# A change to a kernel

A Trainium2 kernel in raw Bass. Each change is traced through the code before it is run; then its result is given, and at the end why.

## The inputs

From the reference program:

~~~python
kernel_name = 'mk_flamingo_gated_d4_seqx_r8_97fbf6'
~~~

The reference program's inputs, by name, type and shape:

~~~text
x: float32 [2, 512, 128]
ctx_1024: float32 [2, 77, 128]
mask_1x1xSxS2_bk1: bool [1, 1, 512, 77]
mask_BxSx1_ik1: int32 [2, 512, 1]
g_xattn: float32 [4]
g_ffn: float32 [4]
L0_xattn_Wq: float32 [128, 128]
L0_xattn_Wk: float32 [128, 128]
L0_xattn_Wv: float32 [128, 128]
L0_xattn_Wp: float32 [128, 128]
L0_xattn_bp: float32 [128]
L0_xattn_lq1: float32 [4]
L0_xattn_lk1: float32 [4]
L0_xattn_lq2: float32 [4]
L0_xattn_lk2: float32 [4]
L0_xattn_subln_w: float32 [8]
L0_ffn_router_w: float32 [128, 8]
L0_ffn_w1: float32 [8, 128, 512]
L0_ffn_w2: float32 [8, 512, 128]
L1_xattn_Wq: float32 [128, 128]
L1_xattn_bq: float32 [128]
L1_xattn_Wk: float32 [128, 128]
L1_xattn_bk: float32 [128]
L1_xattn_Wv: float32 [128, 128]
L1_xattn_bv: float32 [128]
L1_xattn_Wo: float32 [128, 128]
L1_xattn_bo: float32 [128]
L1_ffn_W_r: float32 [128, 128]
L1_ffn_W_k: float32 [128, 128]
L1_ffn_W_v: float32 [128, 128]
L1_ffn_mu_r: float32 [128]
L1_ffn_mu_k: float32 [128]
L2_xattn_Wq: float32 [128, 128]
L2_xattn_bq: float32 [128]
L2_xattn_Wk: float32 [128, 128]
L2_xattn_bk: float32 [128]
L2_xattn_Wv: float32 [128, 128]
L2_xattn_bv: float32 [128]
L2_xattn_Wo: float32 [128, 128]
L2_xattn_bo: float32 [128]
L2_ffn_router_w: float32 [8, 128]
L2_ffn_router_bias: float32 [8]
L2_ffn_sw1: float32 [128, 256]
L2_ffn_sw3: float32 [128, 256]
L2_ffn_sw2: float32 [256, 128]
L2_ffn_ew1: float32 [8, 128, 128]
L2_ffn_ew2: float32 [8, 128, 128]
L3_xattn_Wq: float32 [128, 128]
L3_xattn_bq: float32 [128]
L3_xattn_Wk: float32 [128, 128]
L3_xattn_bk: float32 [128]
L3_xattn_Wv: float32 [128, 128]
L3_xattn_bv: float32 [128]
L3_xattn_Wo: float32 [128, 128]
L3_xattn_bo: float32 [128]
L3_ffn_mosa_router_w: float32 [128, 8]
L3_ffn_mosa_wqkv: float32 [128, 8, 192]
L3_ffn_mosa_wo: float32 [512, 128]
L3_ffn_dense_wqkv: float32 [128, 8, 192]
L3_ffn_dense_wo: float32 [512, 128]
~~~

## The kernel

This version passes the check below. Parts that the changes do not touch are left out, as marked.

~~~python
from contextlib import ExitStack
import numpy as np
import concourse.bass as bass
from concourse import mybir
F32 = mybir.dt.float32
I32 = mybir.dt.int32
U8 = mybir.dt.uint8
ALU = mybir.AluOpType
ACT = mybir.ActivationFunctionType
AX = mybir.AxisListType
D = 128
B = 2
# ... lines 13 to 27 left out
for _c in ATTN:
    _c["rows"] = _c["nh"] * SK
    _c["chunks"] = [(c, min(128, _c["rows"] - c)) for c in range(0, _c["rows"], 128)]
# ... lines 31 to 41 left out
for _b in range(B):
    SPARSE += [(_b, s) for s in ("gather", "angles", "turn0", "swapped", "qk", "v", "turn1", "scores", "turn2",
# ... lines 44 to 57 left out
def signals(c):
    units = B * c["nsub"]
    parts = units * len(c["chunks"])
    first = B if c["layer"] == 0 else 0
    return dict(q_zeroed=1, keys=1, k_placed=1, values=B, v_placed=B, query=B if c["layer"] == 0 else units, q_placed=units,
                k_built=units, scores=units * TB, left=len(pool_tiles(c)) * units,
                max_taken=len(pool_tiles(c)) * units, diffs=(TB - len(pool_tiles(c))) * units,
                pool_diffs=len(pool_tiles(c)) * units, exps=units * TB,
                turned_keys=parts, even=units * ((len(c["chunks"]) + 1) // 2), odd=units * (len(c["chunks"]) // 2),
                weighed=units, o_taken=units,
# ... lines 68 to 73 left out
def copied(a, u, j):
    c, side = ATTN[a], "odd" if j % 2 else "even"
    per = (len(c["chunks"]) + 1 - j % 2) // 2
# ... lines 77 to 80 left out
def columns(*widths):
# ... lines 82 to 85 left out
    out["_"] = at
# ... lines 87 to 96 left out
def constants():
    c = np.zeros((128, CONST["_"]), np.float32)
# ... lines 99 to 122 left out
    d = np.zeros((128, CONST3["_"]), np.float32)
# ... lines 124 to 138 left out
def build(nc, A, out):
    with ExitStack() as ctx:
# ... lines 141 to 148 left out
        cst = sb("cst", [128, CONST["_"]])
        cst3 = sb("cst3", [128, CONST3["_"]])
        cols = sb("cols", [128, COLS["_"]])
        rows = sb("rows", [1, ROWS["_"]])
# ... lines 153 to 164 left out
        wlate = sb("wlate", [128, 3 * 512 + 512])
# ... lines 166 to 271 left out
        lot = {name: n for n, group in enumerate(loads) for name, _ in group}
        @block.sync
        def _(sp):
# ... lines 275 to 302 left out
        def _(pe):
# ... lines 304 to 320 left out
                                               rstd[:, b, t:t + 1].to_broadcast([128, 128]), ident)
                last.then_inc(S("ln_bcast"), 1)
            def layernorm(i):
                for part in (ln_centre, ln_variance, ln_spread):
                    for b in range(B):
                        part(i, b)
            def context(a, w, vbias):
                c = ATTN[a]
                nsub, qd, chunks = c["nsub"], c["qd"], c["chunks"]
                s_ = lambda n: S("at_" + n)
                arrived(pe, *(["ctx", "wa0"] if a == 0 else [f"wa{c['layer']}"]))
                for s in range(nsub):
                    last = mm(PS[0:qd, KBANK[a] + s // 2, (s % 2) * 154:(s % 2) * 154 + 154], w[:, 1, s * qd:(s + 1) * qd],
                              ctxr[:, :, 0:SK])
                if vbias:
                    last = mm(PS[:, KBANK[a], 400:401], w[:, 3, :], V(vbias))
                last.then_inc(s_("keys"), 1)
                for b in range(B):
                    if b == 1 and a == 0:
                        pe.wait_ge(s_("v_placed"), 1)
                    for j, (c0, m) in enumerate(chunks):
                        o = PS[0:m, VBANK[a][b] + j // 4, (j % 4) * 128:(j % 4) * 128 + 128]
                        last = mm(o, ctxr[:, b, c0:c0 + m], w[:, 2, :])
                    last.then_inc(s_("values"), 1)
            def attention(a, i, w):
                c = ATTN[a]
                nsub, nh, qd = c["nsub"], c["nh"], c["qd"]
                chunks = c["chunks"]
                s_ = lambda n: S("at_" + n)
                if a == 0:
                    for b in range(B):
                        ln_centre(0, b)
                    context(0, w, None)
                    for part in (ln_variance, ln_spread):
                        for b in range(B):
                            part(0, b)
                else:
                    layernorm(i)
                pe.wait_ge(s_("k_placed"), before(a, "k_placed") + 1)
                for b in range(B):
                    pe.wait_ge(S("ln_h"), 2 * i + b + 1)
                    if a == 0:
                        mm(PS[:, 4 + b, :], w[:, 0, :], h[b]).then_inc(s_("query"), 1)
                    else:
                        if b == 1:
                            pe.wait_ge(s_("v_placed"), before(a, "v_placed") + 2)
                        for s in range(nsub):
                            mm(PS[0:qd, 4 + 2 * b + s, :], w[:, 0, s * qd:(s + 1) * qd], h[b]).then_inc(s_("query"), 1)
                units = [(b, s) for b in range(B) for s in range(nsub)]
                pe.wait_ge(S("pool_set"), POOL_SET["ones"])
                pe.wait_ge(s_("q_zeroed"), before(a, "q_zeroed") + 1)
                def scores(u, t):
                    b, s = units[u]
                    if s == 0 and t == 0:
                        pe.wait_ge(s_("k_built"), before(a, "k_built") + nsub * (b + 1))
                        pe.wait_ge(s_("q_placed"), before(a, "q_placed") + nsub * (b + 1))
                    n = TB * u + t
                    if n >= 2:
                        v_, t_ = divmod(n - 2, TB)
                        name = "left" if t_ in pool_tiles(c) else "diffs"
                        pe.wait_ge(s_(name), tile_done(a, name, v_, t_))
                    if u > 0 and t == 0:
                        pe.wait_ge(s_("even"), copied(a, u - 1, 0))
                        pe.wait_ge(s_("odd"), copied(a, u - 1, 1))
                    if u > 0 and t == 1 and len(chunks) == 5:
                        pe.wait_ge(s_("even"), copied(a, u - 1, 4))
                    for j in range(c["rows"] // 308):
                        last = mm(PS[:, 2 * (n % 2) + j, 0:308], QA[:, b, s, t * 128:(t + 1) * 128],
                                  KA[a][:, b, s, j * 308:(j + 1) * 308])
                    last.then_inc(s_("scores"), 1)
                def turn_keys(u):
                    if u == 0:
                        pe.wait_ge(s_("q_placed"), before(a, "q_placed") + nsub * B)
                    turned = lambda j, t: nc.tensor.transpose(
                        PS[0:chunks[j][1], TURNED_BANK[j], t * 128:(t + 1) * 128],
                        WQ[a][t][:, chunks[j][0]:chunks[j][0] + chunks[j][1]], ident)
                    early = min(len(chunks), 4)
                    pe.wait_ge(s_("exps"), before(a, "exps") + TB * u + TB - 1)
                    for j in range(early):
                        for t in range(TB - 1):
                            turned(j, t)
                    pe.wait_ge(s_("exps"), before(a, "exps") + TB * (u + 1))
                    for j in range(len(chunks)):
                        for t in range(TB - 1 if j < early else 0, TB):
                            last = turned(j, t)
                        last.then_inc(s_("turned_keys"), 1)
                def weigh(u, j):
                    b, s = units[u]
                    m = chunks[j][1]
                    pe.wait_ge(s_("odd" if j % 2 else "even"), copied(a, u, j))
                    if j == 0 and u > 0:
                        pe.wait_ge(s_("o_taken"), before(a, "o_taken") + u)
                    width = 64 + nh
                    for t in range(TB):
                        last = mm(PS[:, 6, t * width:(t + 1) * width], WK[a][j][0:m, t * 128:(t + 1) * 128],
                                  VA[a][0:m, b, s % 2, j, :], start=(j == 0 and t == 0), stop=(j == len(chunks) - 1))
                    if j == len(chunks) - 1:
                        last.then_inc(s_("weighed"), 1)
                def turn(b):
                    if a == 0:
                        pe.wait_ge(s_("rms_done"), b + 1)
                    pe.wait_ge(s_("o_taken"), before(a, "o_taken") + nsub * (b + 1))
                    if b == 1:
                        pe.wait_ge(s_("y_placed"), before(a, "y_placed") + 1)
                    for t in range(TB):
                        last = nc.tensor.transpose(PS[:, 7, t * 128:(t + 1) * 128], OT[:, b, 0, t * 128:(t + 1) * 128],
                                                   ident)
                    last.then_inc(s_("turned"), 1)
                def project(b):
                    pe.wait_ge(s_("att_done"), before(a, "att_done") + b + 1)
                    mm(PS[:, 7, :], w[:, 3, :], att[:, b, :]).then_inc(s_("projected"), 1)
                def ending(b):
                    if a == 0 and b == 0:
                        for _ in range(2):
                            yield lambda: None
                    yield lambda: turn(b)
                    yield lambda: project(b)
                todo = []
                def step():
                    if todo:
                        todo.pop(0)()
                for t in range(TB):
                    scores(0, t)
                for u in range(len(units)):
                    turn_keys(u)
                    if u + 1 < len(units):
                        scores(u + 1, 0)
                        scores(u + 1, 1)
                    weigh(u, 0)
                    if u + 1 < len(units):
                        scores(u + 1, 2)
                        scores(u + 1, 3)
                    weigh(u, 1)
                    step()
                    for j in range(2, len(chunks)):
                        weigh(u, j)
                    if units[u][1] == nsub - 1:
                        todo += ending(units[u][0])
                    if units[u][0] == 1 and u + 1 < len(units):
                        step()
                ln_centre(i + 1, 0)
                if a > 0:
                    step()
                ln_variance(i + 1, 0)
                if a > 0:
                    step()
                ln_spread(i + 1, 0)
                while todo:
                    step()
                pe.wait_ge(s_("y_placed"), before(a, "y_placed") + B)
            def moe():
                arrived(pe, "rw0")
                for b in range(B):
                    if b == 0:
                        ln_centre(1, 1)
                    else:
                        ln_variance(1, 1)
                        ln_spread(1, 1)
                    pe.wait_ge(S("ln_h"), 2 + b + 1)
                    for t in range(TB):
                        n = b * TB + t
                        nc.tensor.transpose(PS[:, 4 + b, t * 128:(t + 1) * 128], h[b][:, t * 128:(t + 1) * 128], ident)
                        last = mm(PS[:, 6, n * 8:n * 8 + 8], h[b][:, t * 128:(t + 1) * 128], rw0[:, 0:8])
                    last.then_inc(S("moe_logits"), 1)
                pe.wait_ge(S("moe_htok"), 2)
                context(1, wa2, "bv2")
                pe.wait_ge(S("at_k_placed"), 2)
                pe.wait_ge(S("moe_prefix"), 1)
                mm(PS[:, 7, 0:64], C("tri"), rt[:, 3, :], stop=False)
                mm(PS[:, 7, 0:64], C("ones"), rt[:, 4, :], start=False).then_inc(S("moe_cum"), 1)
                for t in range(NT):
                    pe.wait_ge(S("moe_G"), t + 1)
                    for k in range(2):
                        last = mm(PS[:, k, :], htok[:, t, :], G[:, t % 2, k * 512:(k + 1) * 512],
                                  start=(t == 0), stop=(t == NT - 1))
                    last.then_inc(S("moe_gathered"), 1)
                pe.wait_ge(S("at_v_placed"), 4)
                context(2, wa3, "bv3")
                pe.wait_ge(S("at_k_placed"), 3)
                for t in range(NT):
                    last = nc.tensor.transpose(PS[:, 4 + t // 4, (t % 4) * 128:(t % 4) * 128 + 128],
                                               r8t[:, 5, t:t + 1].to_broadcast([128, 128]), ident)
                last.then_inc(S("moe_slots"), 1)
                for t in range(NT):
                    last = nc.tensor.transpose(PS[:, 6 + t // 4, (t % 4) * 128:(t % 4) * 128 + 128],
                                               r8t[:, 6, t:t + 1].to_broadcast([128, 128]), ident)
                last.then_inc(S("moe_slots"), 1)
                arrived(pe, "w1", "w2")
                pe.wait_ge(S("at_v_placed"), 6)
                pe.wait_ge(S("moe_ein"), 2)
                pe.wait_ge(S("moe_bcopied"), 4)
                def up(e):
                    if e >= 2:
                        pe.wait_ge(S("moe_gelu"), e - 1)
                    for f in range(4):
                        last = mm(PS[:, 4 + e % 2, f * 128:(f + 1) * 128], w1[:, e, f * 128:(f + 1) * 128],
                                  ein[:, e * CAP:(e + 1) * CAP])
                    last.then_inc(S("moe_up"), 1)
                def down(e):
                    pe.wait_ge(S("moe_gelu"), e + 1)
                    if e >= 2:
                        pe.wait_ge(S("moe_eo"), e - 1)
                    for f in range(4):
                        last = mm(PS[:, 6 + e % 2, 0:128], hid[:, e % 2, f * 128:(f + 1) * 128], w2[:, e, f, :],
                                  start=(f == 0), stop=(f == 3))
                    last.then_inc(S("moe_down"), 1)
                def combine(e):
                    pe.wait_ge(S("moe_eo"), e + 1)
                    pe.wait_ge(S("moe_GT"), e + 1)
                    for k in range(2):
# ... lines 531 to 626 left out
            def final_layer():
# ... lines 628 to 641 left out
                def scores(u, t):
                    r, z = divmod(u, 2)
                    if u == 0:
                        pe.wait_ge(S("d_first"), 2)
                        pe.wait_ge(S("d_raw"), 8)
                        pe.wait_ge(S("d_swap"), 8)
                    else:
                        pe.wait_ge(S("d_roped"), 2 * (r + 1))
                        if t == 1:
                            pe.wait_ge(S("d_turned"), 3 * u)
                    mm(PS[:, t, (3 - t) * 128:512], QK[r % 3][0:64, z, t * 128:(t + 1) * 128],
                       QK[r % 3][0:64, 2 + z, 0:(t + 1) * 128]).then_inc(S("d_scores"), 1)
# ... lines 654 to 695 left out
                def sparse(b, s):
# ... lines 697 to 736 left out
                    elif s == "scores":
# ... lines 738 to 783 left out
                for t in ORDER:
                    scores(0, t)
# ... lines 786 to 790 left out
                for u in range(NU):
# ... lines 792 to 795 left out
                    after = lambda *tiles: [scores(u + 1, t) for t in tiles if u + 1 < NU]
# ... lines 797 to 833 left out
        def _(act):
# ... lines 835 to 837 left out
                A_(sq[:, b, :], PS[:, centre_bank(i, b), :], ACT.Square).then_inc(S("ln_act"), 1)
                nc.scalar.copy(xc[:, b, :], PS[:, centre_bank(i, b), :]).then_inc(S("ln_act"), 1)
            def layernorm(i):
                for b in range(B):
                    ln_squares(i, b)
            def context(a, kbias, kfunc, obias):
                c = ATTN[a]
                nsub, qd = c["nsub"], c["qd"]
                s_ = lambda n: S("at_" + n)
                act.wait_ge(s_("keys"), before(a, "keys") + 1)
                if a > 0:
                    act.wait_ge(s_("k_built"), before(a, "k_built"))
                    A_(small[:, 11 + a:12 + a], PS[:, KBANK[a], 400:401], ACT.Identity, bias=V(obias))
                for s in range(nsub):
                    src = PS[0:qd, KBANK[a] + s // 2, (s % 2) * 154:(s % 2) * 154 + 154]
                    dst = kT[0:qd, s, :]
                    if a > 0:
                        last = A_(dst, src, kfunc, bias=V(kbias, qd, s))
                    else:
                        last = nc.scalar.copy(dst, src)
                last.then_inc(s_("k_placed"), 1)
            def attention(a, i, qbias):
                c = ATTN[a]
                nsub, nh, qd = c["nsub"], c["nh"], c["qd"]
                s_ = lambda n: S("at_" + n)
                layernorm(i)
                if a == 0:
                    context(0, None, None, None)
                act.wait_ge(s_("q_zeroed"), before(a, "q_zeroed") + 1)
                for b in range(B):
                    for s in range(nsub):
                        if a == 0:
                            act.wait_ge(s_("query"), before(a, "query") + b + 1)
                            nc.scalar.copy(QA[0:qd, b, s, :],
                                           PS[s * qd:(s + 1) * qd, 4 + b, :]).then_inc(s_("q_placed"), 1)
                        else:
                            act.wait_ge(s_("query"), before(a, "query") + nsub * b + s + 1)
                            A_(QA[0:qd, b, s, :], PS[0:qd, 4 + 2 * b + s, :], ACT.Identity,
                               bias=V(qbias, qd, s)).then_inc(s_("q_placed"), 1)
                units = [(b, s) for b in range(B) for s in range(nsub)]
                chunks = c["chunks"]
                def root(b):
                    act.wait_ge(s_("rms_eps"), b + 1)
                    A_(rmsr[:, b, :, :], rms[:, b, :].rearrange("p (t n) -> p t n", t=TB), ACT.Sqrt).then_inc(s_("rms_r"), 1)
                def project(b):
                    act.wait_ge(s_("projected"), before(a, "projected") + b + 1)
                    A_(yb[:, b, :], PS[:, 7, :], ACT.Identity,
                       bias=V("bp") if a == 0 else small[:, 11 + a:12 + a]).then_inc(s_("y_placed"), 1)
                todo = []
                def step():
                    if todo:
                        todo.pop(0)()
                nothing = lambda: None
                def out(u, t):
                    if a != 1:
                        n = TB * u + t
                        nb = c["rows"] // 308
                        act.wait_ge(s_("scores"), before(a, "scores") + n + 1)
                        nc.scalar.copy(WQ[a][t][:, 0:c["rows"]].rearrange("p (j n) -> p j n", j=nb),
                                       PS[:, 2 * (n % 2):2 * (n % 2) + nb, 0:308]).then_inc(s_("left"), 1)
                def weights(u, t):
                    name = "pool_diffs" if t in pool_tiles(c) else "diffs"
                    act.wait_ge(s_(name), tile_done(a, name, u, t))
                    tile = WQ[a][t][:, 0:c["rows"]]
                    A_(tile, tile, ACT.Exp, scale=c["scale"]).then_inc(s_("exps"), 1)
                def unit_weights(u):
                    out(u, 0)
                    weights(u, 0)
                    out(u, 2)
                    for t in range(1, TB):
                        weights(u, t)
                unit_weights(0)
                for u, (b, s) in enumerate(units):
                    for j in range(1, len(chunks), 2):
                        m = chunks[j][1]
                        g = u * len(chunks) + j
                        act.wait_ge(s_("turned_keys"), before(a, "turned_keys") + g + 1)
                        nc.scalar.copy(WK[a][j][0:m, :], PS[0:m, TURNED_BANK[j], :]).then_inc(s_("odd"), 1)
                    if u + 1 < len(units):
                        unit_weights(u + 1)
                    step()
                    if s == nsub - 1:
                        if a == 0:
                            todo += [lambda b=b: root(b)] + [nothing] * (2 if b == 0 else 0)
                        else:
                            todo += [nothing]
                        todo += [lambda b=b: project(b)]
                    if b == 1 and u + 1 < len(units):
                        step()
                ln_squares(i + 1, 0)
                while todo:
                    step()
            def moe():
                ln_squares(1, 1)
                for b in range(B):
                    act.wait_ge(S("moe_logits"), b + 1)
                    nc.scalar.copy(htok[:, b * TB:(b + 1) * TB, :],
                                   PS[:, 4 + b, :].rearrange("p (t f) -> p t f", t=TB)).then_inc(S("moe_htok"), 1)
                act.wait_ge(S("moe_diff"), 1)
                A_(rt[:, 2, :], rt[:, 1, :], ACT.Exp).then_inc(S("moe_exp"), 1)
                context(1, "bk2", ACT.Identity, "bo2")
                context(2, "bk3", ACT.Tanh, "bo3")
                act.wait_ge(S("moe_slots"), 1)
                for k in range(2):
                    nc.scalar.copy(destb[:, k * 512:(k + 1) * 512], PS[:, 4 + k, :]).then_inc(S("moe_bcopied"), 1)
                act.wait_ge(S("moe_slots"), 2)
                for k in range(2):
                    nc.scalar.copy(gateb[:, k * 512:(k + 1) * 512], PS[:, 6 + k, :]).then_inc(S("moe_bcopied"), 1)
                for e in range(E):
                    act.wait_ge(S("moe_up"), e + 1)
                    if e >= 2:
                        act.wait_ge(S("moe_down"), e - 1)
                    A_(hid[:, e % 2, :], PS[:, 4 + e % 2, :], ACT.Gelu_apprx_tanh).then_inc(S("moe_gelu"), 1)
            def linear():
                layernorm(2)
                for b in range(B):
                    act.wait_ge(S("lin_num"), b + 1)
                    nc.scalar.copy(yb[:, b, :], PS[:, 2 * b, :]).then_inc(S("lin_numc"), 1)
                for b in range(B):
                    act.wait_ge(S("lin_proj"), b + 1)
                    act.wait_ge(S("lin_att"), b + 1)
                    A_(yb[:, b, :], PS[:, 6 + b, :], ACT.Identity, bias=V("bo1")).then_inc(S("lin_y"), 1)
            def rwkv():
                layernorm(3)
                for b in range(B):
                    act.wait_ge(S("mix_up"), 2 * b + 1)
                    A_(yb[:, b, :], PS[:, 4 + 2 * b, :], ACT.Sigmoid).then_inc(S("mix_act"), 1)
                    act.wait_ge(S("mix_up"), 2 * b + 2)
                    A_(PTB[:, b, :], PS[:, 5 + 2 * b, :], ACT.Relu).then_inc(S("mix_act"), 1)
            def experts():
                ln_squares(5, 1)
                act.wait_ge(S("ex_logits"), 1)
                A_(rt[:, 0, :], PS[:, 6, 0:64], ACT.Sigmoid).then_inc(S("ex_sig"), 1)
                for n in range(20):
                    act.wait_ge(S("ex_up"), 2 * n + 1)
                    if n >= 4:
                        act.wait_ge(S("ex_prod"), n - 3)
                    A_(PTB[:, 4 + n % 4, :], PS[:, 2 + n % 2, :],
                       ACT.Silu if n < 4 else ACT.Gelu).then_inc(S("ex_act"), 1)
            def final_layer():
                def pair(r, j):
                    act.wait_ge(S("d_pair"), 3 * r + j + 1)
                    if r >= 3:
                        act.wait_ge(S("d_scores"), 2 * TB * (r - 2))
                    for z in range(2):
                        nc.scalar.copy(QK[r % 3][0:64, 2 * j + z, :],
                                       PS[64 * z:64 * z + 64, pair_bank(r, j), :]).then_inc(S("d_raw"), 1)
                def router(b):
                    act.wait_ge(S("sp_router"), b + 1)
                    nc.scalar.copy(wk[32 * b:32 * b + 8, :], PS[0:8, 4 + b, :]).then_inc(S("sp_work"), 1)
                    act.wait_ge(S("sp_tokens"), b + 1)
                    nc.scalar.copy(htok[:, b * TB:(b + 1) * TB, :],
                                   PS[:, 6 + b, :].rearrange("p (t f) -> p t f", t=TB)).then_inc(S("sp_htok"), 1)
                def values(n):
                    act.wait_ge(S("d_values"), n + 1)
                    nc.scalar.copy(VD[n].rearrange("p (q c d) -> p q c d", q=4, c=3)[:, :, 0:3:2, :],
                                   PS[:, 6 + n % 2, :].rearrange("p (q c d) -> p q c d", q=4, c=2)
                                   ).then_inc(S("d_v_placed"), 1)
                def exps(u, *tiles):
                    for t in tiles:
                        act.wait_ge(S("d_max"), TB * u + ORDER.index(t) + 1)
                        A_(PQ[t], PS[:, t, (3 - t) * 128:512], ACT.Exp, scale=HP ** -0.5,
                           bias=mxd[:, u % 2, t:t + 1]).then_inc(S("d_exps"), 1)
                def sparse(b, s):
                    if s in ("gather", "v", "weights", "sums") or s and s[:4] == "turn":
                        out, p = {"gather": (xg, 128), "v": (spv[:, 0, :], 64), "weights": (spv[:, 1, :], 64),
                                  "sums": (spo, 64)}.get(s) or (GT[int(s[4:])], 128)
# ... lines 1005 to 1013 left out
                    elif s == "scores":
# ... lines 1015 to 1072 left out
        def _(dve):
# ... lines 1074 to 1094 left out
            def context(a):
                c = ATTN[a]
                nh, chunks = c["nh"], c["chunks"]
                s_ = lambda n: S("at_" + n)
                vm = C("vmask8" if nh == 8 else "vmask16").rearrange("p (c f) -> p c f", f=64)
                full = [j for j, (_, m) in enumerate(chunks) if m == 128]
                for b in range(B):
                    dve.wait_ge(s_("values"), before(a, "values") + b + 1)
                    for z in range(2):
# ... lines 1104 to 1107 left out
                        m = chunks[-1][1]
# ... lines 1109 to 1112 left out
            def attention(a, i, layer):
                c = ATTN[a]
                nsub, nh, qd = c["nsub"], c["nh"], c["qd"]
                chunks = c["chunks"]
# ... lines 1117 to 1120 left out
                units = [(b, s) for b in range(B) for s in range(nsub)]
                def differences(u, t):
                    b, s = units[u]
                    n = TB * u + t
                    nb = c["rows"] // 308
                    view = lambda x: x.rearrange("p (j h k) -> p j h k", j=nb, k=SK)
                    tile = view(WQ[a][t][:, 0:c["rows"]])
                    src = PS[:, 2 * (n % 2):2 * (n % 2) + nb, 0:308].rearrange("p j (h k) -> p j h k", k=SK)
                    m = mx[:, n % 2, 0:nh]
                    dve.wait_ge(s_("scores"), before(a, "scores") + n + 1)
                    if a == 1:
                        for j in range(nb):
                            ins = v.tensor_tensor(tile[:, j], src[:, j], mbias[:, t, :].unsqueeze(1).to_broadcast([128, 4, SK]),
                                                  ALU.add)
                        ins.then_inc(s_("left"), 1)
                        dve.wait_ge(s_("left"), tile_done(a, "left", u, t))
                        src = tile
                        if n >= 2:
                            dve.wait_ge(s_("pool_diffs"), before(a, "pool_diffs") + n - 1)
                        link(v.tensor_reduce(m.rearrange("p (j h) -> p j h", j=nb), src, AX.X, ALU.max))
                        v.tensor_scalar(m, m, 0.5 * NEG, None, ALU.max).then_inc(s_("max_taken"), 1)
                    elif t in pool_tiles(c):
                        dve.wait_ge(s_("left"), tile_done(a, "left", u, t))
                        if u or t:
                            w_, t_ = divmod(n - 2, TB)
                            dve.wait_ge(s_("pool_diffs"), tile_done(a, "pool_diffs", w_, t_))
                        v.tensor_reduce(m.rearrange("p (j h) -> p j h", j=nb), tile, AX.X, ALU.max).then_inc(s_("max_taken"), 1)
                    else:
                        link(v.tensor_reduce(m.rearrange("p (j h) -> p j h", j=nb), src, AX.X, ALU.max))
                        mb = m.rearrange("p (j h) -> p j h", j=nb).unsqueeze(3).to_broadcast([128, nb, 4, SK])
                        v.tensor_tensor(tile, src, mb, ALU.subtract).then_inc(s_("diffs"), 1)
                def take(u):
                    b, s = units[u]
                    dve.wait_ge(s_("weighed"), before(a, "weighed") + u + 1)
                    z = s % 2
                    o = PS[:, 6, 0:TB * (64 + nh)].rearrange("p (t n) -> p t n", t=TB)
                    heads = lambda t: t.rearrange("p t (n f) -> p t n f", n=nh)
                    link(v.reciprocal(rec[:, b, :, 0:nh], o[:, :, 64:64 + nh]))
                    share = rec[:, b, :, 0:nh].unsqueeze(3).to_broadcast([128, TB, nh, 64 // nh])
                    dst = OT[:, b, 0, :].rearrange("p (t f) -> p t f", t=TB)[:, :, 64 * z:64 * z + 64]
                    if s < 2:
                        v.tensor_tensor(heads(dst), heads(o[:, :, 0:64]), share, ALU.mult).then_inc(s_("o_taken"), 1)
                    else:
                        second = OT[:, b, 1, 0:TB * 64].rearrange("p (t f) -> p t f", t=TB)
                        link(v.tensor_tensor(heads(second), heads(o[:, :, 0:64]), share, ALU.mult))
                        v.scalar_tensor_tensor(dst, second, small[:, 4:5], dst, ALU.mult, ALU.add).then_inc(s_("o_taken"), 1)
                def mean_squares(b):
                    dve.wait_ge(s_("o_taken"), nsub * (b + 1))
                    link(v.tensor_tensor(OT[:, b, 1, :], OT[:, b, 0, :], OT[:, b, 0, :], ALU.mult))
                    link(v.tensor_reduce(rms[:, b, :], OT[:, b, 1, :].rearrange("p (n f) -> p n f", f=8), AX.X, ALU.add))
                    link(v.tensor_scalar(rms[:, b, :], rms[:, b, :], 1.0 / 8.0, EPS, ALU.mult, ALU.add))
                    v.reciprocal(rms[:, b, :], rms[:, b, :]).then_inc(s_("rms_eps"), 1)
                def scale(b):
                    dve.wait_ge(s_("rms_r"), b + 1)
                    sums = OT[:, b, 0, :].rearrange("p (n f) -> p n f", f=8)
                    v.tensor_tensor(sums, sums, rmsr[:, b, :, :].rearrange("p t n -> p (t n)").unsqueeze(2)
                                    .to_broadcast([128, 64, 8]), ALU.mult).then_inc(s_("rms_done"), 1)
                def place(b):
                    dve.wait_ge(s_("turned"), before(a, "turned") + b + 1)
                    if a == 0:
                        ins = v.tensor_scalar(att[:, b, :], PS[:, 7, :], small[:, 5:6], None, ALU.mult)
                    else:
                        ins = v.tensor_copy(att[:, b, :], PS[:, 7, :])
                    ins.then_inc(s_("att_done"), 1)
                def add(b):
                    dve.wait_ge(s_("y_placed"), before(a, "y_placed") + b + 1)
                    if a == 2:
                        link(v.tensor_tensor(yb[:, b, :], yb[:, b, :], mask3f[:, b * T:(b + 1) * T], ALU.mult))
                    residual(b, layer)
                todo = []
                def step():
                    if todo:
                        todo.pop(0)()
                for t in range(TB):
                    differences(0, t)
                for u, (b, s) in enumerate(units):
                    for j in range(0, len(chunks), 2):
                        m = chunks[j][1]
                        g = u * len(chunks) + j
                        dve.wait_ge(s_("turned_keys"), before(a, "turned_keys") + g + 1)
                        v.tensor_copy(WK[a][j][0:m, :], PS[0:m, TURNED_BANK[j], :]).then_inc(s_("even"), 1)
                    for t in range(TB):
                        if u + 1 < len(units):
                            differences(u + 1, t)
                    step()
                    take(u)
                    if s == nsub - 1:
                        if a == 0:
                            mean_squares(b)
                            todo += [lambda: None] if b == 0 else []
                            todo += [lambda b=b: scale(b)]
                        todo += [lambda b=b: place(b), lambda b=b: add(b)]
                    if b == 1 and u + 1 < len(units):
                        step()
                if a > 0:
                    step()
                ln_eps(i + 1, 0)
                if a > 0:
                    step()
                ln_scale(i + 1, 0)
                while todo:
                    step()
            def first_max(vals, out_, tmp, m):
                v3 = lambda t: t.rearrange("p (t e) -> p t e", e=8)
                link(v.tensor_reduce(m, v3(vals), AX.X, ALU.max))
                link(v.tensor_tensor(v3(tmp), v3(vals), m.unsqueeze(2).to_broadcast([128, 8, 8]), ALU.is_equal))
                link(v.tensor_tensor(tmp, tmp, C("firstw"), ALU.mult))
                link(v.tensor_reduce(m, v3(tmp), AX.X, ALU.max))
                link(v.tensor_tensor(v3(out_), v3(tmp), m.unsqueeze(2).to_broadcast([128, 8, 8]), ALU.is_equal))
            v3 = lambda t: t.rearrange("p (t e) -> p t e", e=8)
            def moe():
                ln_eps(1, 1)
                ln_scale(1, 1)
                dve.wait_ge(S("moe_logits"), 2)
                link(v.tensor_copy(rt[:, 0, :], PS[:, 6, 0:64]))
                link(v.tensor_reduce(r8t[:, 0, :], v3(rt[:, 0, :]), AX.X, ALU.max))
                v.tensor_tensor(v3(rt[:, 1, :]), v3(rt[:, 0, :]), r8t[:, 0, :].unsqueeze(2).to_broadcast([128, 8, 8]),
                                ALU.subtract).then_inc(S("moe_diff"), 1)
                first_max(rt[:, 0, :], rt[:, 3, :], rt[:, 5, :], r8t[:, 1, :])
                link(v.memset(rt[:, 4, 0:8], 0.0))
                for t in range(1, NT):
                    ins = v.tensor_tensor(rt[:, 4, t * 8:t * 8 + 8], rt[:, 4, t * 8 - 8:t * 8], rt[:, 3, t * 8 - 8:t * 8],
                                          ALU.add)
                    if t < NT - 1:
                        link(ins)
                ins.then_inc(S("moe_prefix"), 1)
                dve.wait_ge(S("moe_exp"), 1)
                link(v.tensor_reduce(r8t[:, 7, :], v3(rt[:, 2, :]), AX.X, ALU.add))
                link(v.reciprocal(r8t[:, 6, :], r8t[:, 7, :]))
                dve.wait_ge(S("moe_cum"), 1)
                link(v.tensor_tensor(rt[:, 6, :], PS[:, 7, 0:64], rt[:, 3, :], ALU.mult))
                link(v.tensor_reduce(r8t[:, 2, :], v3(rt[:, 6, :]), AX.X, ALU.add))
                link(v.tensor_tensor(rt[:, 7, :], C("slot0"), rt[:, 3, :], ALU.mult))
                link(v.tensor_reduce(r8t[:, 3, :], v3(rt[:, 7, :]), AX.X, ALU.add))
                link(v.tensor_scalar(r8t[:, 4, :], r8t[:, 2, :], float(CAP), 4096.0, ALU.is_gt, ALU.mult))
                link(v.tensor_tensor(r8t[:, 4, :], r8t[:, 4, :], r8t[:, 3, :], ALU.add))
                link(v.scalar_tensor_tensor(r8t[:, 5, :], r8t[:, 2, :], -1.0, r8t[:, 4, :], ALU.add, ALU.add))
                dve.wait_ge(S("pool_set"), POOL_SET["iota"])
                for t in range(NT):
                    if t >= 2:
                        dve.wait_ge(S("moe_gathered"), t - 1)
                    if t == 2:
                        context(1)
                    v.tensor_scalar(G[:, t % 2, :], pool_iota[:], r8t[:, 5, t:t + 1], None,
                                    ALU.is_equal).then_inc(S("moe_G"), 1)
                dve.wait_ge(S("moe_gathered"), NT)
                for k in range(2):
                    v.tensor_copy(ein[:, k * 512:(k + 1) * 512], PS[:, k, :]).then_inc(S("moe_ein"), 1)
                context(2)
                dve.wait_ge(S("moe_bcopied"), 4)
                for e in range(E):
                    if e >= 2:
                        dve.wait_ge(S("moe_combined"), e - 1)
                    v.tensor_scalar(G[:, e % 2, :], destb[:], C("slotid")[:, e:e + 1], None,
                                    ALU.is_equal).then_inc(S("moe_GT"), 1)
                    dve.wait_ge(S("moe_down"), e + 1)
                    v.tensor_copy(eo[:, e % 2, :], PS[:, 6 + e % 2, 0:128]).then_inc(S("moe_eo"), 1)
                dve.wait_ge(S("moe_combined"), E)
                for b in range(B):
                    link(v.tensor_tensor(yb[:, b, :], gateb[:, b * T:(b + 1) * T], PS[:, 2 + b, :], ALU.mult))
                    residual(b, 4)
            def linear():
                dve.wait_ge(S("lin_kv"), 1)
                link(v.tensor_scalar(kf[:], PS[0:SK, 4, 0:256].rearrange("p (b f) -> p b f", b=B), 8 ** -0.5, 0.0,
                                     ALU.mult, ALU.max))
                link(v.tensor_scalar(kf[:], kf[:], 1e-6, None, ALU.add))
                v.tensor_copy(vs[:], PS[0:SK, 4, 256:512].rearrange("p (b f) -> p b f", b=B)).then_inc(S("lin_kf"), 1)
                layernorm(2)
                dve.wait_ge(S("lin_sum"), 1)
                v.tensor_tensor(kvm[:], PS[:, 5, 0:256].rearrange("p (b f) -> p b f", b=B),
                                C("block8").unsqueeze(1).to_broadcast([128, B, 128]), ALU.mult)
                v.tensor_tensor(ksh[:], PS[:, 5, 256:288].rearrange("p (b f) -> p b f", b=B),
                                C("head8").unsqueeze(1).to_broadcast([128, B, 16]), ALU.mult).then_inc(S("lin_kvm"), 1)
# ... lines 1294 to 1358 left out
            def final_layer():
# ... lines 1360 to 1400 left out
                def sparse(b, s):
# ... lines 1402 to 1436 left out
                    elif s == "scores":
# ... lines 1438 to 1530 left out
        def _(pool):
# ... lines 1532 to 1615 left out
def layout(i):
# ... lines 1617 to 1646 left out
    cols = np.zeros((128, COLS["_"]), f)
# ... lines 1648 to 1681 left out
~~~

## The check

Each version is built for the chip and then run in the instruction-level simulator with its race detector on. The run must end, and the outputs must be finite and agree with the reference within bounds. A version can fail by a data race, a semaphore race, a deadlock, NaN or inf, wrong values, a read of memory that it has not written, or a refusal by the build. The simulator fills memory that was never written with NaN and refuses most reads of bytes that still belong to an earlier tile.

## Change 1, to the kernel above

~~~diff
--- before.py
+++ after.py
@@ -401,6 +401,8 @@
                             turned(j, t)
                     pe.wait_ge(s_("exps"), before(a, "exps") + TB * (u + 1))
                     for j in range(len(chunks)):
+                        if j == early and u + 1 < len(units):
+                            scores(u + 1, 0)
                         for t in range(TB - 1 if j < early else 0, TB):
                             last = turned(j, t)
                         last.then_inc(s_("turned_keys"), 1)
@@ -444,7 +446,8 @@
                 for u in range(len(units)):
                     turn_keys(u)
                     if u + 1 < len(units):
-                        scores(u + 1, 0)
+                        if len(chunks) <= 4:
+                            scores(u + 1, 0)
                         scores(u + 1, 1)
                     weigh(u, 0)
                     if u + 1 < len(units):
~~~

### Trace

1. The diff, hunk by hunk.
   - Hunk 1, in `turn_keys(u)`: before chunk `j == early`, `scores(u + 1, 0)` is issued. It reads QA and KA, writes PSUM banks `2 * (n % 2) + j`, and increments `at_scores`.
   - Hunk 2, in the unit loop: the old call to `scores(u + 1, 0)` stays only for `len(chunks) <= 4`.

2. Where does the new call fire? `early = min(len(chunks), 4)`, so `j == early` needs at least 5 chunks. With 616 rows (nh = 8, SK = 77) the chunks start at 0, 128, 256, 384 and 512, which makes 5, the last of 104 columns. With 308 rows there are 3 chunks, and hunk 2 keeps the old call. Each case issues the score tile exactly once, so the counts stay right.

3. Which attention has 5 chunks? The ATTN table is left out. For a = 0, `rms` has 64 groups of 8 values, over 4 token tiles of 128 columns. `take` gives each head `64 // nh` columns; groups of 8 fit nh = 8, hence 616 rows and 5 chunks. The printed test `len(chunks) == 5` also shows that such a case exists.

4. Can the moved waits deadlock? Take u = 0, a = 0: `scores(1, 0)` has n = 4. It waits for tile (0, 2), which was finished before its exp. It also waits for `copied(a, 0, 0)` and `copied(a, 0, 1)`. Chunks 0 to 3 have already incremented `turned_keys`, so DVE can copy chunk 0 and ACT chunk 1. At a middle unit with s = 0, the waits on `k_built` and `q_placed` are those that stood just after chunk 4. Nothing printed makes them need chunk 4. No cycle appears.

5. PSUM: does tile n = 4(u+1) hit the bank of chunk 4? n is even, so banks 0 and 1 are written. `TURNED_BANK` is left out, but `scores` waits for chunk 4's copy only at t == 1, whose tile uses banks 2 and 3. That fits chunk 4 in one of those. Chunks 0 and 1 are guarded by the two waits. No conflict is shown here.

6. SBUF: what did the old order protect? `turned(4, t)` reads `WQ[a][t][:, 512:616]` for t = 0 to 3. Formerly all these transposes preceded `scores(u + 1, 0)` on PE. The Trainium skill, on TensorE, says that matmuls start and complete in program order, so the increment of `at_scores` also meant that the transposes had read WQ. Now that increment comes before them.

7. Who writes WQ next on DVE? `differences(u + 1, 0)` comes after the loop over even chunks, which waits for `turned_keys` at g + 1 with j = 4. That is 5 for u = 0. DVE stays behind the transposes.

8. Who writes WQ next on ACT? Its loop is `for j in range(1, len(chunks), 2)`, so j = 1 and 3; its last wait is for `turned_keys` ≥ 4 at u = 0. Then `unit_weights(1)` calls `out(1, 0)`, which for `a != 1` does `act.wait_ge(s_("scores"), before(a, "scores") + n + 1)`, with n = 4, value 5. It then copies PSUM banks 0 and 1 into `WQ[a][0][:, 0:616]`. No wait covers chunk 4.

9. Can another chain order them? `scores(1, 0)` raises the count to 5 while PE still has `turned(4, 0)` to `turned(4, 3)` to run. `turned(4, 0)` reads columns 512:616 of `WQ[0][0]`, exactly bytes in the ACT write. ACT's other preceding waits concern chunks 1 and 3. DVE's stronger wait gives ACT nothing, since `out` waits on no DVE increment after it. The read and write are unordered.

10. Other trips. For u = 1 to the second last unit the same pair recurs, with counts raised by 5 for `turned_keys` and 4 for `scores`. At the last unit `u + 1 < len(units)` is false, and the race does not arise. `out(u + 1, 2)` waits for a later score tile, issued after `turn_keys`, and closes. `at_scores` is still raised by PE alone, in the same order.

11. Weighing: the counts and PSUM waits hold and no cycle is seen. The unordered WQ read by PE against the ACT copy exists in the first unit of a = 0 on the printed waits, and the race detector should report it before any output comparison. The forecast is a data race.

Verdict before the run: it fails with a data race (chance of passing: 5 in 100).

### Result

The version failed with a data race.

~~~text
RaceCondition: Single-core race (core 0)
WRITE(wlate) without proper synchronization with prior op READ(wlate) which is PE instruction #61, but this WRITE is only synchronized with PE instructions through #60.
Prior Instruction I-167 :  PE Matmult out=[dt.float32@PS_set+1024:[[4096, 104], [1, 128]]] in=[dt.float32@cst_set:[[1377, 128], [1, 128]], dt.float32@wlate_set+512:[[2048, 128], [1, 104]]] start_tensor_calc=True stop_tensor_calc=True is_transpose=True tile_size=(128, 128) tile_position=(0, 0) 
Current Instruction I-2724 : ACT TensorCopy wait:S[at_scores]>=5 out=[dt.float32@wlate_set:[[2048, 128], [1, 616]]] in=[dt.float32@PS_set:[[4096, 128], [512, 2], [1, 308]]]  update:S[at_left]++1
~~~

## Trying a fix

Steps 8 and 9 found this fault. I-167, PE #61, is `turned(4, 0)` reading 104 columns at `wlate_set+512`; I-2724 is ACT's `out(1, 0)`, released by `at_scores` >= 5 and covering PE only through #60. ACT needs its own wait for the last chunk's `turned_keys`.

~~~diff
--- before.py
+++ after.py
@@ -918,4 +918,5 @@
                         nc.scalar.copy(WK[a][j][0:m, :], PS[0:m, TURNED_BANK[j], :]).then_inc(s_("odd"), 1)
                     if u + 1 < len(units):
+                        act.wait_ge(s_("turned_keys"), before(a, "turned_keys") + (u + 1) * len(chunks))
                         unit_weights(u + 1)
                     step()
~~~

The wait is for 5 at u = 0 and 5 more per unit, so all chunk 4 transposes precede the copy into WQ. PE reaches that count after ACT's copy of chunk 1, which stands before the new wait, so no cycle appears. The next unit's increments follow its exps, hence this wait. With 3 chunks the count is also reached before the score tile. The remaining risk is a left-out user of the old order. Chance of passing: 91 in 100.

The patched version passed the check.

The run confirms that ACT's missing wait was the fault; the patched version was not run on a chip. The patch cures it: the score tile stays ahead of chunk 4, but ACT's copy can no longer overlap those transposes. The wait also stands where 3 chunks or `a == 1` leave nothing to cure, since later waits already imply it; for `a == 1` that rests on Pool's code behind `pool_diffs`, which is left out. The wait could stand in `out`, at `t == 0` and `u > 0`, for the value `before(a, "turned_keys") + u * len(chunks)`; that form was not run.

## Why change 1 failed

The rule comes from the message and the code: a write must be ordered after every earlier read of the same bytes, and an increment does not vouch for what its engine does after it. In the passing kernel the same ACT code was safe because PE issued all transposes of the unit before the score matmul whose increment `out` awaits.

On a chip the bytes are equally unguarded, but the transposes follow the matmul at once and the copy reaches column 512 late. Whether data would be spoiled is not run.

The trace in hindsight. Steps 8 and 9 decided it, and they hold. Step 3 rested on the left-out ATTN table and step 5 on the left-out `TURNED_BANK`. The message settles both for this attention: the copy takes 2 times 308 = 616 columns, and chunk 4, with 104 partitions of output, goes to 1024 / 512 = bank 2, outside the two banks of the moved score tile. Step 4's finding of no cycle is borne out by the patched version, which keeps the early score tile and ran to its end. The race of step 10's later units was not run, since the failing version stopped at the first; the patched version orders those units too.

To carry over. When an increment moves earlier on an in-order engine, list the instructions that it passes. Each consumer waiting on it that conflicts with the bytes that those instructions read or write needs another wait that covers them, as DVE has here and ACT had not.
